# A change to a kernel

A Trainium2 kernel in raw Bass. Each change is traced through the code before it is run; then its result is given, and at the end why.

## The inputs

From the reference program:

~~~python
kernel_name = 'mk_macaron_d1_jaxref_r8_6294f9'
~~~

The reference program's inputs, by name, type and shape:

~~~text
L0_attn_u: float32 [2, 1024, 512]
L0_attn_Lambda_ri: float32 [64, 2]
L0_attn_p_ri: float32 [64, 2]
L0_attn_q_ri: float32 [64, 2]
L0_attn_Vc_ri: float32 [64, 64, 2]
L0_attn_Ct_ri: float32 [1, 64, 2]
L0_attn_Bp: float32 [64, 1]
L0_attn_D: float32 [1]
L0_attn_log_step: float32 [1]
L0_ffn_gate_q: int32 [1376, 512]
L0_ffn_gate_scale: float32 [1376]
L0_ffn_gate_A: float32 [512, 32]
L0_ffn_gate_B: float32 [32, 1376]
L0_ffn_up_q: int32 [1376, 512]
L0_ffn_up_scale: float32 [1376]
L0_ffn_up_A: float32 [512, 32]
L0_ffn_up_B: float32 [32, 1376]
L0_ffn_down_q: int32 [512, 1376]
L0_ffn_down_scale: float32 [512]
L0_ffn_down_A: float32 [1376, 32]
L0_ffn_down_B: float32 [32, 512]
~~~

## The kernel

This version passes the check below. Parts that the changes do not touch are left out, as marked.

~~~python
from contextlib import ExitStack
import concourse.bass as bass
from concourse import mybir
ALU = mybir.AluOpType
ACT = mybir.ActivationFunctionType
F32, F16, I32 = mybir.dt.float32, mybir.dt.float16, mybir.dt.int32
P = 128
Q_ZERO, Q_STEP, LR_SCALE, EPS = 7.5, 0.005, 0.02, 1e-5
Z_SCALE = 2.0 ** 9
A_SCALE = B_SCALE = 2.0 ** 8
P_SCALE = 2.0 ** 4
H_SCALE = 2.0 ** 2
LR_OUT = LR_SCALE / (P_SCALE * B_SCALE)
CHUNKS = [(0, 2), (2, 5), (5, 8), (8, 11)]
def s4_macaron(nc, x_d, state_d, step_d, gq_d, uq_d, dq_d, scales_d, ds_d, a_d, b_d, da_d, db_d,
               omega_d, opk_d, tab_d, out_d):
# ... lines 17 to 23 stand in the diff
    SUBS = T // P
    TILES = T // 512
    N2 = 2 * TILES
    TS = 4
    L = H
    HH = H // 2
# ... lines 30 to 34 left out
    FAST = 2
# ... lines 36 to 44 left out
    with ExitStack() as ctx:
        def sb(name, shape, dt=F32):
            return ctx.enter_context(nc.sbuf_tensor(name, shape, dt))
        def sem(name):
            return ctx.enter_context(nc.semaphore(name))
        pair = [ctx.enter_context(nc.psum_tensor(f"banks{2 * i}_{2 * i + 1}", [P, 2, 512], F32)) for i in range(4)]
        bank = [pair[i // 2][:, i % 2, :] for i in range(8)]
# ... lines 52 to 58 left out
        X = sb("X", [P, SUBS, H])
# ... lines 60 to 73 left out
        ring = sb("ring", [P, 7552])
        PT = sb("PT", [P, 2, 512], F16)
# ... lines 76 to 86 left out
        c_bias = sb("c_bias", [P, SUBS])
        c_veps = sb("c_veps", [P, SUBS])
# ... lines 89 to 112 stand in the diff
            for d in free:
                size *= d
            words = size if dt != F16 else size // 2
            piece = flat[0:n, start:start + words]
            if dt != F32:
                piece = piece.bitcast(dt)
            if len(free) > 1:
                dims = "abcd"[:len(free)]
                piece = piece.rearrange(f"p ({' '.join(dims)}) -> p {' '.join(dims)}",
                                        **dict(zip(dims[1:], free[1:])))
            return piece
# ... lines 124 to 139 left out
        gq_raw = view(ring, 0, P, KH, I, dt=I32)
        up_raw = [view(hT_all, m0 * 512, P, KH, min(m1 * P, I) - m0 * P, dt=I32) for m0, m1 in CHUNKS]
        DQ = 7
        dq_early = [view(ring, KH * I, P, 4, H, dt=I32), view(xT_all, 2048, P, DQ - 4, H, dt=I32)]
# ... lines 144 to 158 stand in the diff
        s_dq = [sem(f"down_part{c}_loaded") for c in range(2)]
        s_scale_in = sem("gate_up_scales_loaded")
# ... lines 161 to 165 left out
        s_omega = sem("omega_loaded")
        s_tab = sem("tables_loaded")
        s_released = sem("transpose_released")
        s_out = sem("out_stored")
        s_const = sem("constants_ready")
        s_ident = sem("identities_ready")
        s_gcast = sem("gate_cast")
        s_ucast = sem("up_cast")
        s_dcast = sem("down_cast")
# ... lines 175 to 185 left out
        s_inverse = sem("s4_inverses_ready")
        s_bmm = sem("s4_b_mm")
        s_bread = sem("s4_b_copied")
        s_exp = sem("s4_step_exp")
# ... lines 190 to 203 stand in the diff
                    return sem(f"ffn_{what}")
                def two(what):
# ... lines 206 to 230 left out
        c_zs, c_zhi, c_z16 = sem("conv_zs"), sem("conv_z_hi"), sem("conv_z16")
# ... lines 232 to 237 stand in the diff
            if count > 0:
                eng.wait_ge(semaphore, count)
        def p_bank(n, i):
            return bank[4 + i % 3] if n == 0 else bank[1] if n <= FAST else bank[2]
# ... lines 242 to 245 left out
        def _(sp):
            for j in range(TS):
                sp.dma_start(X[:, j, :], x_v[:, j, :]).then_inc(s_x[j], 16)
            gq_v = gq_d.rearrange("(k p) i -> p k i", p=P)
            uq_v = uq_d.rearrange("(k p) i -> p k i", p=P)
            for c, (m0, m1) in enumerate(CHUNKS):
                cols = slice(m0 * P, min(m1 * P, I))
                sp.dma_start(gq_raw[:, :, cols], gq_v[:, :, cols]).then_inc(s_q[c], 16)
                sp.dma_start(up_raw[c], uq_v[:, :, cols]).then_inc(s_q[c], 16)
                if c == 0:
                    for g in range(2):
                        sp.dma_start(b_raw[:, g, :], b_d[:, g, :]).then_inc(s_lrb[g], 16)
            sp.dma_start(X[:, TS:2 * TS, :], x_v[:, TS:2 * TS, :]).then_inc(s_xrest[0], 16)
            sp.dma_start(da_raw, da_d).then_inc(s_lrd, 16)
            sp.dma_start(db_raw, db_d).then_inc(s_lrd, 16)
            sp.dma_start(d_scale[:, :], ds_d.partition_broadcast(P)).then_inc(s_lrd, 16)
            for part, (m0, m1) in zip(dq_early, ((0, 4), (4, DQ))):
                sp.dma_start(part, dq_d[m0 * P:m1 * P, :].rearrange("(m p) h -> p m h", p=P)).then_inc(s_dq[0], 16)
            sp.dma_start(state[:, :], state_d).then_inc(s_kin, 16)
            sp.dma_start(opk[:, :, :], opk_d).then_inc(s_kin, 16)
            sp.dma_start(X[:, 2 * TS:SUBS, :], x_v[:, 2 * TS:SUBS, :]).then_inc(s_xrest[1], 16)
            sp.wait_ge(s_gcast, len(CHUNKS))
# ... lines 268 to 274 stand in the diff
                if n <= FAST:
                    sp.wait_ge(f.ul_mm, n * M)
                else:
                    sp.wait_ge(f.lr_up, block(n, 0))
                sp.sem_inc(s_released, 1)
                sp.dma_start(PT[:, :, cols], p_stack[:, i % 2, :, :, :].rearrange("p g a r -> p (g a r)"),
                             transpose=True).then_inc(f.PT[i % 2], 16)
            def x_transposes(n):
                for j in range(TS):
                    sp.wait_ge(f.z16, n * TS + j + 1)
                    sp.sem_inc(s_released, 1)
# ... lines 286 to 288 left out
            def quarter_transpose(n, j, a):
                q = 2 * (n - FAST) + j
                sp.wait_ge((f.zq_hi, f.zq_lo)[a], (4, 2)[a] * (q + 1))
                sp.sem_inc(s_released, 1)
# ... lines 293 to 298 stand in the diff
                after(sp, c_mm, i - TS + 1)
                sp.dma_start(czT[:, q, :, :, :].rearrange("p a k t -> p (a k) t"),
                             cz16[:, q, :, :].rearrange("p a h -> p (a h)"), transpose=True)\
                    .then_inc(c_zT[q], 16)
            def stores(n):
                for j in range(TS):
                    s = (n - TILES) * TS + j
                    sp.wait_ge(f.x_out, SUBS + s + 1)
                    sp.dma_start(out_v[:, s:s + 1, :], X[:, s:s + 1, :]).then_inc(s_out, 16)
            for n in range(N2):
# ... lines 309 to 312 left out
                if n + 1 < FAST:
                    sp.wait_ge(f.u_mm, (n + 1) * M)
                    x_transposes(n + 1)
                elif n + 1 < N2:
                    if n < FAST:
                        sp.wait_ge(f.u_mm, (n + 1) * M)
                    else:
                        sp.wait_ge(f.p7, block(n + 1, 0))
# ... lines 321 to 328 left out
                if n + 1 < N2:
# ... lines 330 to 337 stand in the diff
            sp.wait_ge(s_out, 16 * SUBS)
# ... lines 339 to 348 stand in the diff
            def ln_rstd(n, *order):
# ... lines 350 to 355 left out
            def cast_gate(c):
                cols = slice(CHUNKS[c][0] * P, min(CHUNKS[c][1] * P, I))
# ... lines 358 to 361 left out
            def link(ins):
                steps[0] += 1
                ins.then_inc(s_kp, 1)
                pool.wait_ge(s_kp, steps[0])
# ... lines 366 to 372 stand in the diff
                pool.tensor_scalar(den[:, 0, :], omega[:, 0, :], a_step[:, 1:2], None, ALU.mult)
                pool.tensor_scalar(dsq[:, 0, :], omega[:, 1, :], nlam[:, 0:1], None, ALU.mult)
                link(pool.tensor_scalar(dsq[:, 1, :], omega[:, 2, :], lam[:, 1:2], None, ALU.mult))
                link(pool.tensor_tensor(den[:, 0, :], den[:, 0, :], dsq[:, 0, :], ALU.add))
                link(pool.tensor_tensor(den[:, 0, :], den[:, 0, :], dsq[:, 1, :], ALU.add))
                pool.tensor_scalar(den[:, 1, :], omega[:, 2, :], a_step[:, 2:3], None, ALU.mult)
                link(pool.tensor_scalar(dsq[:, 1, :], omega[:, 1, :], nlam[:, 1:2], None, ALU.mult))
                link(pool.tensor_tensor(den[:, 1, :], den[:, 1, :], dsq[:, 1, :], ALU.add))
                pool.tensor_tensor(dsq[:, 0, :], den[:, 0, :], den[:, 0, :], ALU.mult)
# ... lines 382 to 388 stand in the diff
                subs = slice(c * TS, (c + 1) * TS)
# ... lines 390 to 408 left out
            def z_low(n, j, half):
                q, ops = 2 * (n - FAST) + j, (slice(0, 4), slice(4, 7))[half]
                pool.wait_ge(f.zq_hi, 4 * q + 3 + half)
# ... lines 412 to 415 left out
            pool.tensor_tensor(a_w[:, :, 2 * R:4 * R], a_raw, a_w[:, :, 0:2 * R], ALU.subtract).then_inc(s_aw, 1)
            ln_rstd(0, 3)
            cast_gate(0)
            for g, wb in enumerate((gb_w, ub_w)):
                pool.wait_ge(s_lrb[g], 16)
                pool.tensor_scalar(wb[:, :], b_raw[:, g, :], B_SCALE, 0.0, ALU.mult, ALU.add).then_inc(s_bhi[g], 1)
            for c in range(1, len(CHUNKS)):
                cast_gate(c)
            for m in range(M):
# ... lines 425 to 428 left out
                pool.tensor_scalar(dw[0:rows[m], m, 0:H], dq_raw(m)[0:rows[m], :], -Q_ZERO, 1.0,
# ... lines 430 to 435 stand in the diff
            ln_rstd(2, 2)
            z_low(2, 0, 1)
# ... lines 438 to 446 stand in the diff
                    conv_rstds(c)
# ... lines 448 to 467 left out
        def _(act):
            act.dma_start(step_in[:, :], step_d.partition_broadcast(P)).then_inc(s_step_in, 16)
# ... lines 470 to 476 stand in the diff
                if n * TS + i < TS + 2:
# ... lines 478 to 480 left out
                for slot, part in ((0, 0), (3, 0), (2, 1)):
                    last = nc.scalar.activation(
# ... lines 483 to 485 left out
                last.then_inc(f.p_hi, 1)
            def p_out(j):
                act.wait_ge(f.p_t0, j + 1)
                nc.scalar.activation(PT[:, :, j * P:(j + 1) * P],
                                     bank[7][:, 0:P].bitcast(F16).rearrange("p (a t) -> p a t", a=2),
                                     ACT.Copy).then_inc(f.PT0, 1)
            def pd_high(n, j):
# ... lines 493 to 495 left out
                for slot, col in ((0, 0), (3, 0), (2, R)):
                    last = nc.scalar.activation(pd_stack[:, j % 2, slot, :], acc(j)[:, 1, HH + col:HH + col + R],
# ... lines 498 to 521 left out
            def sum_silu(n, m):
# ... lines 523 to 525 left out
                nc.scalar.activation(silu[0:r, b, :].rearrange("p (c t) -> p c t", c=2), gate_sums(m), ACT.Silu,
                                     scale=LR_OUT).then_inc(f.silu[b], 1)
# ... lines 528 to 567 left out
            def fast_blocks(n, c):
                for m in range(M):
# ... lines 570 to 579 left out
                    nc.scalar.activation(t_gate[s][0:r, 1, :], bank[4 * s + 1][0:r, 0:HH], ACT.Copy,
                                         scale=scales[0:r, 0, m:m + 1]).then_inc(f.t5, 1)
# ... lines 582 to 595 left out
            def tile(n):
                more, s4, c = n + 1 < N2, n + 1 == FAST, conv_group(n)
                if n < FAST:
                    plain_blocks(n)
                else:
                    fast_blocks(n, c)
                if more and n >= FAST:
                    for i in range(4):
                        z_high(n + 1, 1, i)
                (gate_silu if n < FAST else sum_silu)(n, M - 1)
                h_high(n, M - 1)
                if n + 1 == FAST:
                    for i in range(4):
                        z_high(n + 1, 1, i)
                if c is not None:
                    conv_norm(c * TS + 3)
                    conv_high(c * TS + 3)
                pd_high(n, 0)
                pd_high(n, 1)
                pd_copy(n, 0)
# ... lines 616 to 623 stand in the diff
                pd_high(n, 2)
                pd_copy(n, 2)
                if more:
                    p_high(n + 1, 2)
                pd_high(n, 3)
                if more:
                    p_high(n + 1, 3)
                pd_copy(n, 3)
            def z_first_high(j):
                act.wait_ge(f.zs, j + 1)
                nc.scalar.activation(z16_plain[:, j, 0, :], zs_plain[:, j % 2, :], ACT.Copy).then_inc(f.zhi, 1)
            def low_rank_a_high():
                act.wait_ge(s_lr, 16)
                nc.scalar.activation(a_w[:, :, 0:2 * R], a_raw, ACT.Copy, scale=A_SCALE).then_inc(s_ahi, 1)
                nc.scalar.activation(a_raw, a_raw, ACT.Copy, scale=A_SCALE).then_inc(s_ahi, 1)
            def cast_up(c):
                act.wait_ge(s_q[c], 32)
                cols = slice(CHUNKS[c][0] * P, min(CHUNKS[c][1] * P, I))
# ... lines 642 to 663 left out
        def _(dve):
# ... lines 665 to 794 left out
            def plain_blocks(n):
                for m in range(M):
# ... lines 797 to 811 left out
                    else:
                        if m == 0:
                            dve.wait_ge(s_xrest[1], 16)
# ... lines 815 to 828 stand in the diff
                for m in range(M + 1):
# ... lines 830 to 839 left out
            def tile(n):
# ... lines 841 to 846 stand in the diff
                if more:
# ... lines 848 to 855 left out
                down_add(n, 1)
# ... lines 857 to 871 stand in the diff
                    p_split(n + 1, 2)
                pd_split(n, 3)
                if c is not None:
                    conv_add(c * TS + 3)
# ... lines 876 to 889 stand in the diff
                V.scalar_tensor_tensor(wb[last, :], b_raw[last, g, :], B_SCALE, wb[last, :],
                                       ALU.mult, ALU.subtract).then_inc(s_bw, 1)
            def down_b():
                dve.wait_ge(s_lrd, 48)
                last = slice(3 * R, 4 * R)
# ... lines 895 to 899 left out
            def down_a():
                V.tensor_scalar(dw[:, :, H:H + R], da_raw, A_SCALE, None, ALU.mult).then_inc(s_dhi, 1)
                dve.wait_ge(s_dhi, 2)
                V.scalar_tensor_tensor(dw[:, :, H + R:H + 2 * R], da_raw, A_SCALE, dw[:, :, H:H + R],
                                       ALU.mult, ALU.subtract).then_inc(s_dw, 1)
            steps = [0]
            def link(ins):
                steps[0] += 1
                ins.then_inc(s_k, 1)
# ... lines 909 to 915 stand in the diff
                link(V.tensor_copy(rr[:, :, 1], pv))
                for i in range(2):
                    lr, li = lv[:, i, 0:1], lv[:, i, 1:2]
                    V.tensor_scalar(vt[:, 0, :], rr[:, 1, :], li, None, ALU.mult)
                    link(V.tensor_scalar(vt[:, 1, :], rr[:, 0, :], li, None, ALU.mult))
                    V.scalar_tensor_tensor(w1[:, 2 * i:2 * i + 2], rr[:, 0, :], lr, vt[:, 0, :],
                                           ALU.mult, ALU.add)
                    link(V.scalar_tensor_tensor(w1[:, 4 + 2 * i:6 + 2 * i], rr[:, 1, :], lr, vt[:, 1, :],
# ... lines 924 to 933 stand in the diff
                for k in halves:
# ... lines 935 to 939 left out
            def product(o, ar, ai, br, bi):
# ... lines 941 to 943 left out
                link(V.tensor_tensor(cw[:, 15, :], ai, br, ALU.mult))
                V.tensor_tensor(cw[:, o, :], cw[:, 12, :], cw[:, 13, :], ALU.subtract)
                link(V.tensor_tensor(cw[:, o + 1, :], cw[:, 14, :], cw[:, 15, :], ALU.add))
# ... lines 947 to 953 stand in the diff
                else:
                    product(4, opk[:, 0, :], opk[:, 1, :], cs[:, :, 3], cs[:, :, 7])
                    link(V.tensor_scalar(cw[:, 4, :], cw[:, 4, :], 1.0, None, ALU.add))
            def s4_roots(part):
                if part == 0:
                    V.tensor_tensor(cw[:, 6, :], cw[:, 4, :], cw[:, 4, :], ALU.mult)
                    link(V.tensor_tensor(cw[:, 7, :], cw[:, 5, :], cw[:, 5, :], ALU.mult))
                    link(V.tensor_tensor(cw[:, 6, :], cw[:, 6, :], cw[:, 7, :], ALU.add))
                    link(V.reciprocal(cw[:, 7, :], cw[:, 6, :]))
                    V.tensor_tensor(cw[:, 8, :], cw[:, 4, :], cw[:, 7, :], ALU.mult)
                    link(V.scalar_tensor_tensor(cw[:, 9, :], cw[:, 5, :], -1.0, cw[:, 7, :],
                                                ALU.mult, ALU.mult))
                else:
                    product(10, cw[:, 2, :], cw[:, 3, :], cw[:, 8, :], cw[:, 9, :])
# ... lines 968 to 1007 stand in the diff
                dve.wait_ge(s_x[j], 16)
# ... lines 1009 to 1036 left out
        def _(pe):
            mm = nc.tensor.matmul
            def x_transpose(j, k, bank_t):
# ... lines 1040 to 1043 left out
                for a in range(2):
                    for c in range(KH):
                        last = nc.tensor.transpose(dst[:, a, c, :], z16_plain[:, j, a, c * P:(c + 1) * P],
                                                   ident16[:, :])
                last.then_inc(f.tp0, 1)
            def p_product(n, i):
# ... lines 1050 to 1065 left out
                for t, (x, c) in enumerate(terms):
                    last = mm(p_bank(n, i)[:, 0:4 * R], x, a_w[:, c, :], start=(t == 0), stop=(t == len(terms) - 1))
# ... lines 1068 to 1081 left out
            def down_pass(n, j, c, blocks):
# ... lines 1083 to 1089 left out
                for m in blocks:
# ... lines 1091 to 1094 left out
                    for a in range(2):
                        last = mm(acc(j)[:, 1 - c, 0:width], hT[0:rows[m], m, a, j * P:(j + 1) * P],
# ... lines 1097 to 1113 left out
            def low_rank(n, g, m):
                b, r, cols = m % 2, rows[m], slice(m * P, m * P + rows[m])
# ... lines 1116 to 1129 left out
                else:
                    sums, ready, done = ((gate_sums(m), f.gate_s, f.lr_gate), (up_sums(m), f.up_s, f.lr_up))[g]
                    pe.wait_ge(ready, block(n, m) + 1)
                    for c in range(2):
                        last = mm(sums[:, c, :], wb[:, cols], PT[:, g, c * HH:(c + 1) * HH], start=False, stop=True,
                                  skip_group_check=True)
                    last.then_inc(done, 1)
            def product(n, g, m):
                b, r, cols = m % 2, rows[m], slice(m * P, m * P + rows[m])
# ... lines 1139 to 1142 left out
                if m == 0 and g == 0 and n:
                    pe.wait_ge(s_bread, 1)
# ... lines 1145 to 1148 left out
                for c in range(KH):
                    for a in range(2):
                        last = mm(dst[0:r, :], wg[:, c, cols], xT_plain[:, a, c, :],
                                  start=(c == 0 and a == 0), stop=(c == KH - 1 and a == 1))
                last.then_inc(done, 1)
            def plain_blocks(n):
                for m in range(M):
                    for g in range(2):
                        if n or m:
# ... lines 1158 to 1165 stand in the diff
                    for a in range(2):
                        last = mm(dst[0:r, 0:HH], w[:, blocks + k, cols], xT[:, a, 2 * op + k, :],
                                  start=(first and k == 0 and a == 0), stop=(k == 1 and a == 1),
                                  skip_group_check=True)
                return last
            def fast_blocks(n):
                c = conv_group(n - 1)
                for m in range(M):
                    s, k = m % 2, block(n, m)
                    up_1, up_2, gate_1, gate_2 = bank[4 * s:4 * s + 4]
                    if m == 0:
                        for j in range(2):
                            pe.wait_ge(f.xTq[j], 32 * (n - FAST + 1))
# ... lines 1179 to 1185 stand in the diff
                    if m == 1:
                        for b in range(2):
                            pe.wait_ge(f.d_read[b], 2 * n)
# ... lines 1189 to 1195 left out
                    if m == 0:
                        pe.wait_ge(f.dsum, n * TS)
# ... lines 1198 to 1207 left out
            def tile(n):
                more, s4, c = n + 1 < N2, n + 1 == FAST, conv_group(n)
# ... lines 1210 to 1224 left out
                pd_transpose(n, 0)
                down_pass(n, 1, 1, LATE)
# ... lines 1227 to 1237 stand in the diff
                if more:
                    p_product(n + 1, 1)
# ... lines 1240 to 1243 left out
                    conv_product(c * TS + 1)
                down_pass(n, 2, 1, EARLY)
# ... lines 1246 to 1253 stand in the diff
                if more:
                    p_product(n + 1, 2)
                if c is not None:
                    conv_product(c * TS + 3)
                down_pass(n, 3, 1, EARLY)
# ... lines 1259 to 1290 stand in the diff
                        last = mm(c_bank[q][:, k * P:L], czT[:, q, a, k, :], toep16[:, t, 0:L - k * P],
                                  start=(k == 0 and a == 0 and t == 0), stop=(k == KH - 1 and t == 1))
                last.then_inc(c_mm, 1)
            pe.wait_ge(s_ident, 2)
# ... lines 1295 to 1297 left out
            def first_products(j):
                pe.wait_ge(f.xT0[j], 1)
                cols = slice(j * P, (j + 1) * P)
                for g, wg in enumerate((gw, uw)):
                    pe.wait_ge((s_gcast, s_ucast)[g], 1)
                    for c in range(KH):
                        for a in range(2):
                            last = mm(bank[g][:, cols], wg[:, c, 0:P], xT_plain[:, a, c, cols],
# ... lines 1306 to 1330 left out
_OUT = ((2, 1024, 512), "float32")
def kernel(**inputs):
# ... lines 1333 to 1337 left out
    H = a["L0_attn_u"].shape[-1]
    I = a["L0_ffn_gate_q"].shape[0]
    M = -(-I // P)
    def columns(v):
        padded = _np.zeros(M * P, v.dtype)
        padded[:I] = v
        return padded.reshape(M, P).T
    down_a = _np.zeros((M * P, a["L0_ffn_down_A"].shape[1]), a["L0_ffn_down_A"].dtype)
# ... lines 1346 to 1359 stand in the diff
        ("gate_q_t", a["L0_ffn_gate_q"].T), ("up_q_t", a["L0_ffn_up_q"].T),
        ("down_q_t", a["L0_ffn_down_q"].T),
        ("scales", _np.stack([columns(a["L0_ffn_gate_scale"]), columns(a["L0_ffn_up_scale"])], axis=1)),
# ... lines 1363 to 1374 left out
    shape, dtype = _OUT
# ... lines 1376 to 1380 left out
~~~

## The check

Each version is built for the chip and then run in the instruction-level simulator with its race detector on. The run must end, and the outputs must be finite and agree with the reference within bounds. A version can fail by a data race, a semaphore race, a deadlock, NaN or inf, wrong values, a read of memory that it has not written, or a refusal by the build. The simulator fills memory that was never written with NaN and refuses most reads of bytes that still belong to an earlier tile.

## Change 1, to the kernel above

~~~diff
--- before.py
+++ after.py
@@ -17,7 +17,7 @@
     T, H = x_d.shape
     I = gq_d.shape[1]
     R = b_d.shape[0] // 4
-    NS = state_d.shape[0]
+    NS = state_d.shape[0] // 2
     KH = H // P
     M = -(-I // P)
     LAST = I - (M - 1) * P
@@ -89,24 +89,24 @@
         c_rstd = sb("c_rstd", [P, SUBS])
         ident = sb("ident", [P, P])
         ident16 = sb("ident16", [P, P], F16)
-        state = sb("state", [NS, 9 + 2 * NS])
+        state = sb("state", [P, 9 + 2 * P])
         lam, pv, lv, bp, vct = (state[:, 0:2], state[:, 2:4],
                                 state[:, 4:8].rearrange("n (i c) -> n i c", i=2),
-                                state[:, 8:9], state[:, 9:9 + 2 * NS].rearrange("n (c m) -> n c m", c=2))
+                                state[0:NS, 8:9], state[0:NS, 9:9 + 2 * P].rearrange("n (c m) -> n c m", c=2))
         step_in = sb("step_in", [P, 2])
-        nlam = sb("nlam", [NS, 2])
-        a_step = sb("a_step", [NS, 3])
-        rr = sb("rr", [NS, 2, 2])
-        w1 = sb("w1", [NS, 8])
-        w2 = sb("w2", [NS, 8])
-        vt = sb("vt", [NS, 2, 2])
+        nlam = sb("nlam", [P, 2])
+        a_step = sb("a_step", [P, 3])
+        rr = sb("rr", [P, 2, 2])
+        w1 = sb("w1", [P, 8])
+        w2 = sb("w2", [P, 8])
+        vt = sb("vt", [P, 2, 2])
         cs = sb("cs", [P, KH, 8])
-        opk = sb("opk", [P, 2, KH])
+        opk = sb("opk", [P, 3, KH])
         cw = sb("cw", [P, 16, KH])
-        d_col = sb("d_col", [P, 1])
-        ones = sb("ones", [1, P])
-        k_max = sb("k_max", [1, 1])
-        k_scale = sb("k_scale", [P, 2])
+        fold = sb("fold", [P, 6, 2])
+        d_first = sb("d_first", [1, 1])
+        k_row_scale = sb("k_row_scale", [1, 3])
+        k_scale = sb("k_scale", [P, 1])
         first_silu = sb("first_silu", [NS, 1])
         def view(flat, start, n, *free, dt=F32):
             size = 1
@@ -144,15 +144,15 @@
         dq_late = view(ring, 0, P, M - DQ, H, dt=I32)
         def dq_raw(m):
             return dq_early[0][:, m, :] if m < 4 else dq_early[1][:, m - 4, :] if m < DQ else dq_late[:, m - DQ, :]
-        omega = view(ring, 2048, NS, 3, L)
-        den, dsq, res = (view(ring, at, NS, 2, L) for at in (3584, 4608, 5632))
-        tab = view(ring, 0, P, 2, KH, L)
-        phase, ptmp, toep = view(ring, 4096, P, 2, KH, P), view(ring, 5120, P, 2, P), view(ring, 5376, P, L)
+        omega = view(ring, 2048, P, 3, L // 2)
+        den, dsq, res = (view(ring, at, P, 2, L // 2) for at in (2816, 3328, 3840))
+        tab = view(ring, 0, P, 2, 2, L)
+        k_row, k_pad = view(ring, 4352, 1, L), view(ring, 5120, 1, 2, P + L, dt=F16)
         cz16 = view(ring, 0, P, TS, 2, H, dt=F16)
         czs = view(ring, 2048, P, 2, H)
         czT = view(ring, 3072, P, TS, 2, KH, P, dt=F16) if False else \
             ring[:, 3072:3072 + TS * H].bitcast(F16).rearrange("p (j a k t) -> p j a k t", j=TS, a=2, k=KH)
-        toep16, dsum = view(ring, 5888, P, 2, L, dt=F16), view(ring, 6656, P, H)
+        toep16, dsum = view(ring, 5760, P, 2, L, dt=F16), view(ring, 6656, P, H)
         s_x = [sem(f"x_sub{j}_loaded") for j in range(TS)]
         s_xrest = [sem(f"x_rest_part{c}_loaded") for c in range(2)]
         s_q = [sem(f"gate_up_chunk{c}_loaded") for c in range(len(CHUNKS))]
@@ -190,14 +190,12 @@
         s_res = sem("s4_resolvents_ready")
         s_vectors = sem("s4_vectors_ready")
         s_cauchy = sem("s4_cauchy_mm")
-        s_phase = sem("s4_phase_ready")
-        s_toep = sem("s4_toeplitz_mm")
-        s_tcopy = sem("s4_toeplitz_copied")
-        s_masked = sem("s4_toeplitz_masked")
-        s_max = sem("s4_toeplitz_max")
-        s_maxmm = sem("s4_max_everywhere")
-        s_kscale = sem("s4_kernel_scale_ready")
-        s_split = sem("s4_toeplitz_split")
+        s_fold = sem("s4_coefficients_folded")
+        s_row = sem("s4_kernel_row_mm")
+        s_rcopy = sem("s4_kernel_row_copied")
+        s_pad = sem("s4_kernel_row_split")
+        s_kscale = sem("s4_kernel_scale_everywhere")
+        s_toep = sem("s4_toeplitz_ready")
         class Ffn:
             def __init__(self):
                 def s(what):
@@ -232,6 +230,8 @@
         c_zT = [sem(f"conv_zT_{q}_ready") for q in range(TS)]
         c_mm, c_out = sem("conv_mm"), sem("conv_out")
         c_bank = (bank[1], bank[3], bank[1], bank[3])
+        def on_rows(row, first, step, *dims):
+            return bass.AP(row.tensor, row.offset + first, [list(row.ap[0]), [step, P], *map(list, dims)])
         def conv_group(n):
             return n - CONV_IN if 0 <= n - CONV_IN < TILES else None
         def after(eng, semaphore, count):
@@ -268,7 +268,9 @@
             sp.dma_start(dq_late[:, 0:M - 1 - DQ, :],
                          dq_d[DQ * P:(M - 1) * P, :].rearrange("(m p) h -> p m h", p=P)).then_inc(s_dq[1], 16)
             sp.dma_start(dq_late[0:LAST, M - 1 - DQ, :], dq_d[(M - 1) * P:I, :]).then_inc(s_dq[1], 16)
-            sp.dma_start(omega, omega_d.partition_broadcast(NS)).then_inc(s_omega, 16)
+            for half in range(2):
+                sp.dma_start(omega[half * NS:(half + 1) * NS, :, :],
+                             omega_d[half, :, :].partition_broadcast(NS)).then_inc(s_omega, 16)
             def p_transpose(n, i):
                 cols = slice(sub(n, i) * P, sub(n, i) * P + P)
                 sp.wait_ge(f.p_stack, n * TS + i + 1)
@@ -293,6 +295,11 @@
                 sp.dma_start(xT[:, a, :, j * P:(j + 1) * P],
                              z16[:, j, a, :, :].rearrange("p s h -> p (s h)"), transpose=True)\
                     .then_inc(f.xTq[j], 16)
+            def kernel_toeplitz():
+                sp.wait_ge(s_pad, 3)
+                sp.dma_start(k_scale[:, :], on_rows(k_row_scale[:, :], 1, 0, [1, 1])).then_inc(s_kscale, 16)
+                for t in range(2):
+                    sp.dma_start(toep16[:, t, :], on_rows(k_pad[:, t, :], P, -1, [1, L])).then_inc(s_toep, 16)
             def conv_transpose(i):
                 q, c = i % TS, i // TS
                 sp.wait_ge(c_z16, i + 1)
@@ -330,8 +337,10 @@
                     for i in range(TS):
                         p_transpose(n + 1, i)
                 if n == 0:
-                    sp.wait_ge(s_res, 2)
+                    sp.wait_ge(s_dcast, M)
                     sp.dma_start(tab, tab_d.rearrange("c (k p) m -> p c k m", p=P)).then_inc(s_tab, 16)
+                if n + 1 == FAST:
+                    kernel_toeplitz()
                 if n > TILES:
                     stores(n - 1)
             stores(N2 - 1)
@@ -339,10 +348,9 @@
         @block_.gpsimd
         def _(pool):
             pool.memset(minus_half[:, :], -0.5).then_inc(s_const, 1)
-            pool.memset(ones[:, :], 1.0).then_inc(s_const, 1)
             pool.memset(ident[:, :], 0.0).then_inc(s_const, 1)
             pool.memset(ident16[:, :], 0.0).then_inc(s_const, 1)
-            pool.wait_ge(s_const, 4)
+            pool.wait_ge(s_const, 3)
             for m in (ident, ident16):
                 pool.affine_select(out=m[:, :], in_=m[:, :], compare_op=ALU.not_equal, fill=1.0, base=0,
                                    pattern=[[-1, P]], channel_multiplier=1).then_inc(s_ident, 1)
@@ -366,7 +374,7 @@
             def s4_norms():
                 pool.wait_ge(s_kin, 32)
                 pool.wait_ge(s_exp, 1)
-                pool.wait_ge(s_omega, 16)
+                pool.wait_ge(s_omega, 32)
                 pool.tensor_scalar(nlam[:, :], lam, -1.0, None, ALU.mult)
                 link(pool.tensor_scalar(a_step[:, 1:2], a_step[:, 0:1], 2.0, None, ALU.mult))
                 link(pool.tensor_tensor(a_step[:, 2:3], nlam[:, 0:1], a_step[:, 1:2], ALU.subtract))
@@ -382,7 +390,7 @@
                 link(pool.tensor_tensor(dsq[:, 1, :], den[:, 1, :], den[:, 1, :], ALU.mult))
                 pool.tensor_tensor(dsq[:, 0, :], dsq[:, 0, :], dsq[:, 1, :], ALU.add).then_inc(s_den, 1)
             def s4_resolvents():
-                pool.wait_ge(s_inverse, 2)
+                pool.wait_ge(s_inverse, 1)
                 pool.tensor_tensor(res[:, 0, :], den[:, 0, :], dsq[:, 1, :], ALU.mult).then_inc(s_res, 1)
                 pool.tensor_tensor(res[:, 1, :], den[:, 1, :], dsq[:, 1, :], ALU.mult).then_inc(s_res, 1)
             def conv_rstds(c):
@@ -430,6 +438,7 @@
                                    ALU.add, ALU.mult).then_inc(s_dcast, 1)
             ln_rstd(1, 2, 3)
             s4_norms()
+            pool.memset(k_pad[:, :, 0:P], 0.0).then_inc(s_pad, 1)
             s4_resolvents()
             ln_rstd(2, 0, 1)
             z_low(2, 0, 0)
@@ -438,9 +447,6 @@
             ln_rstd(2, 3)
             z_low(2, 1, 0)
             z_low(2, 1, 1)
-            pool.wait_ge(s_tcopy, 1)
-            pool.affine_select(out=toep[:, 0:P], in_=toep[:, 0:P], compare_op=ALU.is_ge, fill=0.0, base=0,
-                               pattern=[[1, P]], channel_multiplier=-1).then_inc(s_masked, 1)
             for n in range(FAST, N2):
                 more, c = n + 1 < N2, conv_group(n)
                 if c is not None:
@@ -470,7 +476,7 @@
             act.dma_start(a_raw, a_d.rearrange("(k p) r -> p k r", p=P)).then_inc(s_lr, 16)
             act.dma_start(scales[:, :, :], scales_d).then_inc(s_scale_in, 16)
             act.wait_ge(s_step_in, 16)
-            nc.scalar.activation(a_step[:, 0:1], step_in[0:NS, 0:1], ACT.Exp, scale=-1.0).then_inc(s_exp, 1)
+            nc.scalar.activation(a_step[:, 0:1], step_in[:, 0:1], ACT.Exp, scale=-1.0).then_inc(s_exp, 1)
             nc.scalar.activation(first_silu[:, :], step_in[0:NS, 0:1], ACT.Silu)
             def p_high(n, i):
                 act.wait_ge(f.p_mm, n * TS + i + 1)
@@ -616,8 +622,8 @@
                 if more:
                     p_high(n + 1, 0)
                 if s4:
-                    act.wait_ge(s_toep, 1)
-                    nc.scalar.activation(toep[:, :], bank[0][:, :], ACT.Copy).then_inc(s_tcopy, 1)
+                    act.wait_ge(s_row, 1)
+                    nc.scalar.activation(k_row, bank[0][0:1, :], ACT.Copy).then_inc(s_rcopy, 1)
                 if more:
                     p_high(n + 1, 1)
                 pd_copy(n, 1)
@@ -815,14 +821,14 @@
                         z_step(n + 1, m)
                         if m == 7:
                             conv_stats(n - 1, 3)
-                        if m in (1, 2, 3):
-                            s4_sums(m - 1)
-                        if m in (4, 5):
-                            s4_roots(m - 4)
+                        if m in (0, 1, 2):
+                            s4_sums(m)
+                        if m in (3, 4):
+                            s4_roots(m - 3)
+                        if m == 5:
+                            s4_fold()
                         if m in (2, 4):
                             weight_sum(3, (m - 2) // 2)
-                        if 6 <= m <= 9:
-                            s4_phase(m - 6)
                     if m < M - 1:
                         h_low(n, m)
             def fast_blocks(n):
@@ -841,6 +847,8 @@
                 more, s4, c = n + 1 < N2, n + 1 == FAST, conv_group(n)
                 (plain_blocks if n < FAST else fast_blocks)(n)
                 h_low(n, M - 1)
+                if n == 0:
+                    s4_inverse()
                 pd_split(n, 0)
                 down_read(n, 0)
                 pd_split(n, 1)
@@ -857,15 +865,12 @@
                 if n == 0:
                     weight_sum(2, 0, 1)
                 if s4:
-                    s4_diagonal()
-                    s4_maximum()
+                    s4_row_scale()
                 if c is not None:
                     conv_add(c * TS)
                     conv_add(c * TS + 1)
                 down_read(n, 2)
                 down_add(n, 2)
-                if s4:
-                    s4_scale()
                 if c is not None:
                     conv_add(c * TS + 2)
                 if more:
@@ -876,14 +881,11 @@
                 if n == 0:
                     s4_vectors()
                 if s4:
-                    s4_split()
+                    s4_row_split()
                 if more:
                     p_split(n + 1, 3)
                 down_read(n, 3)
                 down_add(n, 3)
-                if n == 0:
-                    s4_inverse(0)
-                    s4_inverse(1)
             def low_rank_b(g):
                 wb, last = (gb_w, ub_w)[g], slice(3 * R, 4 * R)
                 dve.wait_ge(s_bhi[g], 1)
@@ -909,7 +911,7 @@
                 dve.wait_ge(s_k, steps[0])
             def s4_b_copy():
                 dve.wait_ge(s_bmm, 1)
-                V.tensor_copy(rr[:, :, 0], bank[0][0:NS, 0:2]).then_inc(s_bread, 1)
+                V.tensor_copy(rr[:, :, 0], bank[0][:, 0:2]).then_inc(s_bread, 1)
             def s4_vectors():
                 dve.wait_ge(s_kin, 32)
                 dve.wait_ge(s_bread, 1)
@@ -924,10 +926,9 @@
                                                 ALU.mult, ALU.subtract))
                 V.tensor_copy(w2[:, 0:4], w1[:, 4:8])
                 V.tensor_scalar(w2[:, 4:8], w1[:, 0:4], -1.0, None, ALU.mult).then_inc(s_vectors, 1)
-            def s4_inverse(half):
+            def s4_inverse():
                 dve.wait_ge(s_den, 1)
-                cols = slice(half * L // 2, (half + 1) * L // 2)
-                V.reciprocal(dsq[:, 1, cols], dsq[:, 0, cols]).then_inc(s_inverse, 1)
+                V.reciprocal(dsq[:, 1, :], dsq[:, 0, :]).then_inc(s_inverse, 1)
             def weight_sum(i, *halves):
                 out, a, b, op = ((S1, GATE1, GATE2, ALU.add), (S3, UP1, GATE1, ALU.subtract),
                                  (S2, S1, UP1, ALU.subtract), (S4, UP2, S2, ALU.subtract))[i]
@@ -947,7 +948,7 @@
             def s4_sums(part):
                 if part == 0:
                     dve.wait_ge(s_cauchy, 1)
-                    link(V.tensor_copy(cs[:, :, :], bank[5][:, 0:8 * KH].rearrange("p (k c) -> p k c", c=8)))
+                    link(V.tensor_copy(cs[:, :, :], bank[7][:, 0:8 * KH].rearrange("p (k c) -> p k c", c=8)))
                     product(0, cs[:, :, 1], cs[:, :, 5], cs[:, :, 2], cs[:, :, 6])
                 elif part == 1:
                     product(2, opk[:, 0, :], opk[:, 1, :], cw[:, 0, :], cw[:, 1, :])
@@ -968,40 +969,31 @@
                     V.tensor_tensor(cw[:, 0, :], cs[:, :, 0], cw[:, 10, :], ALU.subtract)
                     link(V.tensor_tensor(cw[:, 1, :], cs[:, :, 4], cw[:, 11, :], ALU.subtract))
                     link(V.tensor_scalar(cw[:, 2:4, :], cw[:, 0:2, :], 2.0 / (L * Z_SCALE), None, ALU.mult))
-            def s4_phase(k):
-                dve.wait_ge(s_tab, 16)
-                at_r, at_i = cw[:, 2, k:k + 1], cw[:, 3, k:k + 1]
-                cos, sin = tab[:, 0, k, 0:P], tab[:, 1, k, 0:P]
-                V.tensor_scalar(ptmp[:, 0, :], sin, at_i, None, ALU.mult)
-                link(V.tensor_scalar(ptmp[:, 1, :], cos, at_i, None, ALU.mult))
-                V.scalar_tensor_tensor(phase[:, 0, k, :], cos, at_r, ptmp[:, 0, :], ALU.mult, ALU.add)
-                link(V.scalar_tensor_tensor(phase[:, 1, k, :], sin, at_r, ptmp[:, 1, :],
-                                            ALU.mult, ALU.subtract))
-                if k == KH - 1:
-                    V.tensor_scalar(d_col[:, :], step_in[:, 1:2], 1.0 / Z_SCALE, None, ALU.mult)\
-                        .then_inc(s_phase, 1)
-            def s4_diagonal():
-                dve.wait_ge(s_phase, 1)
-                dve.wait_ge(s_masked, 1)
-                dve.wait_ge(s_ident, 2)
-                V.scalar_tensor_tensor(toep[:, 0:P], ident[:, :], d_col[:, :], toep[:, 0:P],
-                                       ALU.mult, ALU.add).then_inc(s_masked, 1)
-            def s4_maximum():
-                dve.wait_ge(s_masked, 2)
-                V.tensor_reduce(k_max[:, :], toep[0:1, :], mybir.AxisListType.X, ALU.max,
-                                apply_absolute_value=True).then_inc(s_max, 1)
-            def s4_scale():
-                dve.wait_ge(s_maxmm, 1)
-                V.tensor_scalar(k_scale[:, 0:1], bank[3][:, 256:257], 1e-30, 2.0 ** -13, ALU.max, ALU.mult)\
-                    .then_inc(s_kscale, 1)
-            def s4_split():
-                dve.wait_ge(s_kscale, 1)
-                link(V.reciprocal(k_scale[:, 1:2], k_scale[:, 0:1]))
-                link(V.tensor_scalar(toep[:, :], toep[:, :], k_scale[:, 1:2], None, ALU.mult))
-                link(V.tensor_copy(toep16[:, 0, :], toep[:, :]))
-                V.tensor_tensor(toep16[:, 1, :], toep[:, :], toep16[:, 0, :], ALU.subtract).then_inc(s_split, 1)
+            def s4_fold():
+                lo, hi, one = slice(0, 2), slice(2, 4), opk[:, 2, 0:2]
+                V.tensor_tensor(fold[:, 0, :], cw[:, 2, hi], one, ALU.mult)
+                link(V.tensor_tensor(fold[:, 1, :], cw[:, 3, hi], cw[:, 3, lo], ALU.subtract))
+                V.tensor_tensor(fold[:, 2, :], cw[:, 2, hi], fold[:, 0, :], ALU.subtract)
+                link(V.tensor_tensor(fold[:, 3, :], fold[:, 1, :], one, ALU.mult))
+                V.tensor_tensor(fold[:, 4, :], cw[:, 2, lo], fold[:, 0, :], ALU.add)
+                V.tensor_tensor(fold[:, 5, :], fold[:, 3, :], fold[:, 2, :], ALU.add).then_inc(s_fold, 1)
+                link(V.tensor_scalar(d_first[:, :], step_in[0:1, 1:2], 1.0 / Z_SCALE, None, ALU.mult))
+            def s4_row_scale():
+                dve.wait_ge(s_rcopy, 1)
+                link(V.tensor_tensor(k_row[:, 0:1], k_row[:, 0:1], d_first[:, :], ALU.add))
+                link(V.tensor_reduce(k_row_scale[:, 0:1], k_row, mybir.AxisListType.X, ALU.max,
+                                     apply_absolute_value=True))
+                link(V.tensor_scalar(k_row_scale[:, 1:2], k_row_scale[:, 0:1], 1e-30, 2.0 ** -13, ALU.max, ALU.mult))
+                link(V.reciprocal(k_row_scale[:, 2:3], k_row_scale[:, 1:2]))
+            def s4_row_split():
+                link(V.tensor_scalar(k_row, k_row, k_row_scale[:, 2:3], None, ALU.mult))
+                V.tensor_copy(k_pad[:, 0, P:P + L], k_row).then_inc(s_pad, 1)
+                dve.wait_ge(s_pad, 2)
+                V.tensor_tensor(k_pad[:, 1, P:P + L], k_row, k_pad[:, 0, P:P + L], ALU.subtract).then_inc(s_pad, 1)
             def conv_add(i):
                 dve.wait_ge(c_mm, i + 1)
+                if i == 0:
+                    dve.wait_ge(s_kscale, 16)
                 V.scalar_tensor_tensor(X[:, i, :], c_bank[i % TS][:, :], k_scale[:, 0:1], X[:, i, :],
                                        ALU.mult, ALU.add).then_inc(c_out, 1)
             def x_stats(j):
@@ -1158,8 +1150,6 @@
                             product(n, g, m)
                         if m:
                             low_rank(n, g, m - 1)
-                    if n == 1 and m == 1:
-                        cauchy(n)
             def part(m, dst, blocks, op, first, ks=(0, 1)):
                 r, cols = rows[m], slice(m * P, m * P + rows[m])
                 for k in ks:
@@ -1179,7 +1169,7 @@
                         pe.wait_ge(f.p_stack, (n + 1) * TS)
                         if n == FAST:
                             pe.wait_ge(s_wsum, 8)
-                            pe.wait_ge(s_kscale, 1)
+                            pe.wait_ge(s_rcopy, 1)
                             pe.wait_ge(f.dsum, n * TS)
                         if c is not None:
                             pe.wait_ge(c_out, (c + 1) * TS)
@@ -1227,11 +1217,11 @@
                 if n == 0:
                     pe.wait_ge(s_kin, 32)
                     for v in range(2):
-                        last = mm(bank[0][0:NS, v:v + 1], vct[:, v, :], bp, start=True, stop=True)
+                        last = mm(bank[0][:, v:v + 1], vct[:, v, :], bp, start=True, stop=True)
                     last.then_inc(s_bmm, 1)
                 down_low(n, 0)
                 if s4:
-                    toeplitz()
+                    kernel_row()
                 if c is not None:
                     conv_product(c * TS)
                 down_pass(n, 2, 0, EARLY)
@@ -1246,8 +1236,6 @@
                 pd_transpose(n, 2)
                 down_pass(n, 2, 1, LATE)
                 down_low(n, 2)
-                if s4:
-                    toeplitz_max()
                 if c is not None:
                     conv_product(c * TS + 2)
                 down_pass(n, 3, 0, ALL)
@@ -1259,32 +1247,32 @@
                 if more:
                     p_product(n + 1, 3)
                 pd_transpose(n, 3)
+                if n == 0:
+                    cauchy()
                 down_pass(n, 3, 1, LATE)
                 down_low(n, 3)
-            def cauchy(n):
+            def cauchy():
                 pe.wait_ge(s_res, 2)
                 pe.wait_ge(s_vectors, 1)
-                pe.wait_ge(f.d_read[1], n * 2)
+                pe.wait_ge(f.d_read[0], 2)
                 for k in range(KH):
-                    cols = slice(8 * k, 8 * k + 8)
-                    mm(bank[5][:, cols], res[:, 0, k * P:(k + 1) * P], w1[:, :], start=True, stop=False)
-                    last = mm(bank[5][:, cols], res[:, 1, k * P:(k + 1) * P], w2[:, :], start=False, stop=True)
+                    cols, rows_ = slice(8 * k, 8 * k + 8), slice(k // 2 * NS, (k // 2 + 1) * NS)
+                    at = slice(k % 2 * P, (k % 2 + 1) * P)
+                    mm(bank[7][:, cols], res[rows_, 0, at], w1[rows_, :], start=True, stop=False)
+                    last = mm(bank[7][:, cols], res[rows_, 1, at], w2[rows_, :], start=False, stop=True)
                 last.then_inc(s_cauchy, 1)
-            def toeplitz():
-                pe.wait_ge(s_phase, 1)
-                for k in range(KH):
+            def kernel_row():
+                pe.wait_ge(s_fold, 1)
+                pe.wait_ge(s_tab, 16)
+                for k in range(2):
                     for c in range(2):
-                        last = mm(bank[0][:, :], phase[:, c, k, :], tab[:, c, k, :],
-                                  start=(k == 0 and c == 0), stop=(k == KH - 1 and c == 1))
-                last.then_inc(s_toep, 1)
-            def toeplitz_max():
-                pe.wait_ge(s_const, 4)
-                pe.wait_ge(s_max, 1)
-                mm(bank[3][:, 256:257], ones[:, :], k_max[:, :], start=True, stop=True).then_inc(s_maxmm, 1)
+                        last = mm(bank[0][0:1, :], fold[:, 4 + c, k:k + 1], tab[:, c, k, :],
+                                  start=(k == 0 and c == 0), stop=(k == 1 and c == 1))
+                last.then_inc(s_row, 1)
             def conv_product(i):
                 q, c = i % TS, i // TS
                 pe.wait_ge(c_zT[q], 16 * (c + 1))
-                pe.wait_ge(s_split, 1)
+                pe.wait_ge(s_toep, 32)
                 after(pe, c_out, i - 1)
                 for k in range(KH):
                     for a, t in (0, 0), (1, 0), (0, 1):
@@ -1346,14 +1334,21 @@
     down_a[:I] = a["L0_ffn_down_A"]
     down_a = down_a.reshape(M, P, -1).transpose(1, 0, 2)
     vc = a["L0_attn_Vc_ri"].transpose(1, 2, 0)
+    vc = _np.concatenate([vc, vc], axis=2)
     state = _np.concatenate([a["L0_attn_Lambda_ri"], a["L0_attn_p_ri"], a["L0_attn_Ct_ri"][0],
                              a["L0_attn_q_ri"], a["L0_attn_Bp"], vc.reshape(len(vc), -1)], axis=1)
-    k = _np.arange(H, dtype=_np.float64)
+    state = _np.concatenate([state, state], axis=0)
+    low = _np.arange(H // 2)
+    k = _np.concatenate([low, _np.where(low == 0, H // 2, H - low)])
     w = _np.exp(-2j * _np.pi * k / H)
-    omega = _np.stack([1 - w.real, 1 + w.real, w.imag]).astype(_np.float32)
-    opk = _np.stack([1 + w.real, w.imag]).reshape(2, H // P, P).transpose(2, 0, 1).astype(_np.float32)
-    angle = 2 * _np.pi * (_np.outer(_np.arange(H), _np.arange(H)) % H) / H
-    tab = _np.stack([_np.cos(angle), _np.sin(angle)]).astype(_np.float32)
+    omega = _np.stack([1 - w.real, 1 + w.real, w.imag])
+    omega = omega.reshape(3, 2, H // 2).transpose(1, 0, 2).astype(_np.float32)
+    paired = _np.tile((low > 0).astype(_np.float64), 2)
+    opk = _np.stack([1 + w.real, w.imag, paired]).reshape(3, H // P, P).transpose(2, 0, 1).astype(_np.float32)
+    angle = 2 * _np.pi * (_np.outer(low, _np.arange(H)) % H) / H
+    sines = _np.sin(angle)
+    sines[0] = _np.cos(_np.pi * _np.arange(H))
+    tab = _np.stack([_np.cos(angle), sines]).astype(_np.float32)
     data = [
         ("x", a["L0_attn_u"].reshape(-1, H)), ("state", state),
         ("log_step_d", _np.concatenate([a["L0_attn_log_step"], a["L0_attn_D"]])),
~~~

### Trace

1. Hunks in order.
   - NS becomes rows/2; state, nlam, a_step, rr, w1, w2 and vt get P rows; opk gains a plane; fold, d_first and k_row_scale are new; k_scale shrinks.
   - The ring views den, dsq, res and toep16 move, omega and tab shrink, and k_row and k_pad are new.
   - Semaphores s_fold, s_row, s_rcopy, s_pad, s_toep and s_kscale replace the phase/mask/max set. `on_rows` builds an access pattern.
   - SP: omega in two DMAs, kernel_toeplitz added, tab now waits on s_dcast.
   - Pool: ones dropped, s_const 3, s_omega 32, s_inverse 1, a k_pad memset, the mask removed.
   - ACT copies one row of bank 0. DVE: sums shifted by one m, fold, row scale and row split; inverse moved earlier.
   - PE: cauchy moves to tile 0 and bank 7; kernel_row replaces toeplitz. The host tables change.

2. Shapes. T=2048, H=L=512, KH=4, SUBS=16, TILES=4, N2=8. CHUNKS ends at 11, so M=11. With NS=64, a state row is 2+2+2+2+1+2·128=265 words, equal to `9 + 2 * P`. `vct` [64,2,128] against `bp` [64,1] gives a [128,1] output, duplicating the result on both halves. `rr` then reads all 128 rows of bank 0. The shapes agree.

3. Ring map in words. tab 0–2048; omega 2048–2816; den 2816–3328; dsq 3328–3840; res 3840–4352; k_row 4352–4864; k_pad 2·640 fp16 = 5120–5760; toep16 5760–6272; dsum from 6656. These are disjoint. Overlaps in time are with dq_late (0–2048), the gate raw data, dq_early, and cz16/czs/czT (0–5120).

4. Can tab overwrite dq_late too early? `sp.wait_ge(s_dcast, M)` counts 11 down casts, which include the readers of dq_late (0–2048). Tab no longer reaches omega at 2048, so dropping the s_res wait loses nothing. The same wait covers toep16 over dq_early.

5. Can czT (3072–5120) overwrite k_row while it is read? kernel_toeplitz runs on SP in trip n=1 and waits `s_pad` 3, set by the last DVE read of k_row. Convolution groups appear only at n≥2. cz16 over tab: ACT in tile(1) waits s_row, set when PE has finished reading tab, before its fast blocks. Pool lost its s_tcopy wait, but any visible ring use by pool ends with s_res; its conv lines are partly left out.

6. s_pad counts. Pool memset 1, DVE copy 1, DVE subtract 1. The wait for 2 precedes the subtract, so only memset plus copy can make it. The wait for 3 needs all. s_omega 2×16=32; s_toep 2×16=32, the full total. No partial DMA count is used, as the Trainium skill's DMA page requires.

7. Does `on_rows` address correctly? Start element 128, dims [partition,1], [-1,128], [1,512]: row p reads pad[128-p .. 639-p]. Row 0 reads 128–639, row 127 reads 1–512. All lie inside 640, and only 0–127 hold zeros: toep[p,l]=K[l-p]. The first dim keeps its partition step and later dims stay on partition 0, as the SBUF page demands. Two uncertainties remain: whether the source shape [1,128,512] is accepted against [128,512], and whether `row.tensor` carries the fp16 dtype of the bitcast. The printed lines do not decide either; element counts are equal.

8. k_scale: source `k_row_scale` column 1, step 0 over 128; a repeated source is allowed. conv_add i=0 waits s_kscale 16. Its SBUF writer finishes before that.

9. Mathematics. Old row 0 is Σ ar·cos − ai·sin. For pair j and 512−j: cosine coefficient lo+hi, sine coefficient ai_hi−ai_lo; fold 4 and 5 hold these. For j=0, `one`=0: fold 4 = ar(0), fold 5 = ar(256), and `sines[0]` = cos(πl). Blocks k=0,1 use rows 0–63 and columns 0–255, blocks 2,3 rows 64–127; omega halves match. D is added at k_row[0] only, equal to the diagonal. Correct.

10. Fold order: fold 0 before the linked fold 1; fold 2 before linked fold 3; fold 5 reads both after. Each dependent read follows a link wait. s4_roots(1) at m=4 precedes fold at m=5.

11. Deadlock? cauchy waits s_res, s_vectors, d_read[0]≥2. DVE in tile 0: inverse, then down_read(2), pd_split(0,3), s4_vectors. pd_split(0,3) and p_split(1,2) need PE work issued before cauchy. s4_inverse waits s_den; pool reaches it after the down casts and ln_rstd(1), whose stats tile 1's normalisation needs anyway; the lines that produce them are left out. No cycle shows. SP waiting s_pad 3 at n=1 follows DVE's row split, which needs only PE, ACT and pool's early memset.

12. Does cauchy hit live PSUM? It sits between down passes of j=3. `acc` is left out. The old cauchy paired bank 5 with d_read[1]; the new pairs bank 7 with d_read[0]. That fits even j on banks 6 and 7, already read at count 2. If odd j owned bank 7, j=3's sums would be lost; no printed line settles it. Next writer of bank 7: down_pass(1,0), needing h blocks that DVE produces after the m=0 copy in s4_sums(0). Ordered.

13. Row tiles: K=64 at partitions 0 and 64, into one bank. The PSUM page warns that different row tiles may not access the same bank at once, and PE order alone is its stated gap. k=1 (rows 0–63) then k=2 (rows 64–127) follow with no wait. This is a hardware hazard; whether the check models it is not shown.

14. kernel_row: bank 0 partition 0, K=128, one column of weights, N=512: one bank. ACT waits s_row; fast_blocks(2) waits s_rcopy before reusing bank 0. The removed bank 3 write takes its s_kscale wait with it, harmlessly. s_const 3 matches three memsets.

15. Weighing: ring reuse, counts and algebra all close. Left open are the row tiles of cauchy in bank 7 and the acceptance of the hand-built source pattern. The riskiest access is the cauchy write to bank 7, held by `pe.wait_ge(f.d_read[0], 2)`. The forecast is a pass, with a bank conflict as the leading alternative.

Verdict before the run: it passes the check (chance of passing: 69 in 100).

### Result

The version failed with a data race.

~~~text
PsumBankConflict: PSUM bank conflict (core 0): PE WRITE(banks6_7) and the earlier PE WRITE(banks6_7) both use PSUM bank 7, partitions 0-31, and nothing orders them: the earlier instruction is PE instruction #607 and engine PE is only synchronized with PE instructions through #576. PSUM collision: two Tensor Engine matmuls from different row tiles (stationary operands at SBUF partitions 0 and 64, tiling mode 64x128) write the same PSUM bank quadrant (partitions 0-127 and 0-127) without ordering. The PE array runs different row tiles of one tiling mode concurrently; on trn2 this is NRT error 1004 (PSUM_COLLISION) at 4 or more fp32 columns per matmul and silently wrong sums at 1-2 columns.
Prior Instruction I-5135 :  PE Matmult out=[dt.float32@banks6_7_set+520:[[1024, 128], [1, 8]]] in=[dt.float32@w2_set:[[8, 64], [1, 8]], dt.float32@ring_set+4224:[[7552, 64], [1, 128]]] start_tensor_calc=False stop_tensor_calc=True tile_size=(64, 128) tile_position=(0, 0) 
Current Instruction I-5136 :  PE Matmult out=[dt.float32@banks6_7_set+528:[[1024, 128], [1, 8]]] in=[dt.float32@w1_set+512:[[8, 64], [1, 8]], dt.float32@ring_set+487168:[[7552, 64], [1, 128]]] start_tensor_calc=True stop_tensor_calc=False tile_size=(64, 128) tile_position=(64, 0) 
~~~

## Trying a fix

Step 13 found this. In the message, I-5135 is the k=1 product on `w2`, tile_position (0, 0), at +520; I-5136 is the k=2 product on `w1`, tile_position (64, 0), at +528. PE must wait for the k=1 product's completion before it issues k=2.

~~~diff
--- before.py
+++ after.py
@@ -948,5 +948,5 @@
             def s4_sums(part):
                 if part == 0:
-                    dve.wait_ge(s_cauchy, 1)
+                    dve.wait_ge(s_cauchy, 2)
                     link(V.tensor_copy(cs[:, :, :], bank[7][:, 0:8 * KH].rearrange("p (k c) -> p k c", c=8)))
                     product(0, cs[:, :, 1], cs[:, :, 5], cs[:, :, 2], cs[:, :, 6])
@@ -1257,9 +1257,12 @@
                 pe.wait_ge(f.d_read[0], 2)
                 for k in range(KH):
+                    if k == 2:
+                        pe.wait_ge(s_cauchy, 1)
                     cols, rows_ = slice(8 * k, 8 * k + 8), slice(k // 2 * NS, (k // 2 + 1) * NS)
                     at = slice(k % 2 * P, (k % 2 + 1) * P)
                     mm(bank[7][:, cols], res[rows_, 0, at], w1[rows_, :], start=True, stop=False)
                     last = mm(bank[7][:, cols], res[rows_, 1, at], w2[rows_, :], start=False, stop=True)
-                last.then_inc(s_cauchy, 1)
+                    if k % 2 == 1:
+                        last.then_inc(s_cauchy, 1)
             def kernel_row():
                 pe.wait_ge(s_fold, 1)
~~~

The increment sits on the last product of rows 0-63, so PE starts rows 64-127 only after that completes. The second increment comes after PE's wait, and DVE now waits for both. No new cycle arises, because the first increment is issued before the wait. The remaining risks were hidden behind this stop: the source patterns of `on_rows`, and the ownership of bank 7 beside the j=3 sums. Chance of passing: 72 in 100.

The patched version passed the check.

The pass confirms that the one added wait orders the two row tiles, and that no further fault stops the check; the patched version was not run on a chip. The patch cures the fault and gives up only the overlap of the two halves inside `cauchy`. The cause's "PE must wait" is too strong: writing the second half to another free bank would also separate the tiles.

## Why change 1 failed

The deciding rule is in the Trainium skill's PSUM page: different row tiles may not access one PSUM bank at the same time, and software must order them. Before the change the NS state rows all began at partition 0, so `cauchy` used a single row tile and queue order was enough.

The hazard is the chip's too: the page measured error 1004 for such pairs at four or more fp32 columns, and these have eight.

The trace in hindsight. Step 13 found the exact pair, then set it aside with "whether the check models it is not shown". The check lists data races, and the PSUM page says plainly that software must order such writes. `NS`, `rows_` and the single `bank[7]` are all printed. The hazard was certain in program text, so it should have outranked every open question.

Step 15 compounded this: it called the bank 7 write held by `pe.wait_ge(f.d_read[0], 2)`. That wait precedes the loop and orders nothing between blocks inside it.

The doubts of steps 7 and 12 did not materialise: the patched version keeps `on_rows`, bank 7 and the same `d_read` wait, and passes. Step 12's statement about the next writer of bank 7 leaned on `acc`, which is not printed. The recounted numbers of steps 2, 3 and 6 hold. Step 11's "needs only PE, ACT and pool's early memset" is too narrow: `kernel_row` also waits for `s_tab`, whose DMA SP issues in trip n=0, before it waits for `s_pad`, so no cycle arises from it.

To carry over. When a change places contractions at different start partitions, list the start partition of each matmul's stationary operand beside its output bank. Two row tiles of one tiling mode that write one bank and quadrant, with nothing but program order between them, are a fault, even with disjoint columns.
